# Per-block step schedule for the end of the second sweep, parity-split reciprocal-root state, and a later place for the early aggregation products in each unit

A Trainium2 kernel in raw Bass, reviewed for correctness before it was run.

## The reference

~~~python
import numpy as np
import jax
import jax.numpy as jnp
def _softmax(x, axis=-1):
    return jax.nn.softmax(x, axis=axis)
def _gelu(x):
    return jax.nn.gelu(x, approximate=True)
def _silu(x):
    return jax.nn.silu(x)
def _sigmoid(x):
    return jax.nn.sigmoid(x)
def _layernorm(x, axis=-1, eps=1e-05):
    m = jnp.mean(x, axis=axis, keepdims=True)
    v = jnp.var(x, axis=axis, keepdims=True)
    return (x - m) / jnp.sqrt(v + eps)
def _scatter_add(tgt, idx, src, axis=0):
    return tgt.at[idx].add(src)
def _segment_sum(src, seg, n):
    return jax.ops.segment_sum(src, seg, n)
kernel_name = 'mk_adj_resnorm_d2_adj_r2_2e016f'
def setup_inputs(seed: int=0):
    np.random.seed(seed)
    _w = jnp.asarray
    def _rec_inputs():
        import jax
        import jax.numpy as jnp
        _gk = jax.random.key(seed)
        x = -0.0005207 + 1.001 * jax.random.normal(jax.random.fold_in(_gk, 1), (4096, 128), jnp.float32)
        _w = (1.0 + jnp.arange(4096, dtype=jnp.float32)) ** (-0.5)
        _w = _w / _w.mean()
        _pij = jnp.clip(0.00195312 * _w[:, None] * _w[None, :], 0.0, 1.0)
        _a = jax.random.uniform(jax.random.fold_in(_gk, 2), (4096, 4096)) < _pij
        _a = jnp.logical_or(_a, jnp.eye(4096, dtype=bool))
        _af = _a.astype(jnp.float32)
        _af = _af * jax.random.uniform(jax.random.fold_in(_gk, 3), (4096, 4096), jnp.float32, 0.05, 1)
        adj = _af
        return (x, adj)
    x, adj = _rec_inputs()
    def _L0_gnn_setup():
        import jax, jax.numpy as jnp
        import numpy as np
        N = 4096
        D = 128
        L = 3
        def _cxin_conv(x, a, eps, W, b):
            ax = a @ x
            h = ax + (1.0 + eps[0]) * ax
            for i in range(L):
                h = jax.nn.relu(h @ W[i].T + b[i])
            return h
        key = jax.random.key(seed)
        ks = jax.random.split(key, 8)
        s = 1.0 / np.sqrt(D)
        return {'x1': jax.random.normal(ks[0], (N, D), jnp.float32), 'x2': jax.random.normal(ks[1], (N, D), jnp.float32), 'G1': jax.random.uniform(ks[2], (N, N), jnp.float32), 'G2': jax.random.uniform(ks[3], (N, N), jnp.float32), 'eps1': jnp.zeros((1,), jnp.float32), 'eps2': jnp.zeros((1,), jnp.float32), 'W1': jax.random.normal(ks[4], (L, D, D), jnp.float32) * s, 'b1': jnp.zeros((L, D), jnp.float32), 'W2': jax.random.normal(ks[5], (L, D, D), jnp.float32) * s, 'b2': jnp.zeros((L, D), jnp.float32), 'Wm': jax.random.normal(ks[6], (D, 2 * D), jnp.float32) * (1.0 / np.sqrt(2 * D)), 'bm': jnp.zeros((D,), jnp.float32)}
    _L0_gnn_all = _L0_gnn_setup()
    _L0_gnn_in = {k: v for k, v in _L0_gnn_all.items() if k in ('x2', 'eps1', 'eps2', 'W1', 'b1', 'W2', 'b2', 'Wm', 'bm')}
    del _L0_gnn_all
    def _L1_gnn_setup():
        import jax, jax.numpy as jnp
        import numpy as np
        N = 4096
        F_IN = 128
        F_OUT = 128
        key = jax.random.key(seed)
        k1, k2, k3 = jax.random.split(key, 3)
        H = jax.random.normal(k1, (N, F_IN), dtype=jnp.float32)
        A_tilde = jax.random.uniform(k2, (N, N), dtype=jnp.float32)
        limit = np.sqrt(6.0 / (F_IN + F_OUT)).astype(np.float32)
        W = jax.random.uniform(k3, (F_IN, F_OUT), dtype=jnp.float32, minval=-limit, maxval=limit)
        return {'H': H, 'A_tilde': A_tilde, 'W': W}
    _L1_gnn_all = _L1_gnn_setup()
    _L1_gnn_in = {k: v for k, v in _L1_gnn_all.items() if k in ('W',)}
    del _L1_gnn_all
    return {'x': x, 'adj': adj, 'L0_gnn_x2': _L0_gnn_in['x2'], 'L0_gnn_eps1': _L0_gnn_in['eps1'], 'L0_gnn_eps2': _L0_gnn_in['eps2'], 'L0_gnn_W1': _L0_gnn_in['W1'], 'L0_gnn_b1': _L0_gnn_in['b1'], 'L0_gnn_W2': _L0_gnn_in['W2'], 'L0_gnn_b2': _L0_gnn_in['b2'], 'L0_gnn_Wm': _L0_gnn_in['Wm'], 'L0_gnn_bm': _L0_gnn_in['bm'], 'L1_gnn_W': _L1_gnn_in['W']}
def reference(x, adj, L0_gnn_x2, L0_gnn_eps1, L0_gnn_eps2, L0_gnn_W1, L0_gnn_b1, L0_gnn_W2, L0_gnn_b2, L0_gnn_Wm, L0_gnn_bm, L1_gnn_W):
    import jax
    import jax.numpy as jnp
    def _L0_gnn_ref(x1, x2, G1, G2, eps1, eps2, W1, b1, W2, b2, Wm, bm):
        import jax, jax.numpy as jnp
        import numpy as np
        N = 4096
        D = 128
        L = 3
        def _cxin_conv(x, a, eps, W, b):
            ax = a @ x
            h = ax + (1.0 + eps[0]) * ax
            for i in range(L):
                h = jax.nn.relu(h @ W[i].T + b[i])
            return h
        out1 = _cxin_conv(x1, G1, eps1, W1, b1)
        out2 = _cxin_conv(x2, G2, eps2, W2, b2)
        merged = jnp.concatenate((out1, out2), axis=1)
        return merged @ Wm.T + bm
    def _L1_gnn_ref(H, A_tilde, W):
        import jax, jax.numpy as jnp
        import numpy as np
        N = 4096
        F_IN = 128
        F_OUT = 128
        d_inv_sqrt = jnp.sum(A_tilde, axis=1) ** (-0.5)
        A_norm = d_inv_sqrt[:, None] * A_tilde * d_inv_sqrt[None, :]
        H_next = A_norm @ H @ W
        return jax.nn.relu(H_next)
    x = _layernorm(x + _L0_gnn_ref(x, L0_gnn_x2, adj, adj, L0_gnn_eps1, L0_gnn_eps2, L0_gnn_W1, L0_gnn_b1, L0_gnn_W2, L0_gnn_b2, L0_gnn_Wm, L0_gnn_bm), axis=-1)
    x = _layernorm(x + _L1_gnn_ref(x, adj, L1_gnn_W), axis=-1)
    return x
_drawn_inputs = setup_inputs
def setup_inputs(seed=0):
    import zlib
    import numpy as np
    out = dict(_drawn_inputs(seed))
    spreads = {'L0_gnn_b1': (0.0, 0.1), 'L0_gnn_b2': (0.0, 0.1), 'L0_gnn_bm': (0.0, 0.1)}
    factors = {}
    for name, (base, spread) in spreads.items():
        noise = np.random.default_rng([zlib.crc32(name.encode()), seed]).standard_normal(out[name].shape)
        drawn = base * np.exp(spread * noise) if base else spread * noise
        out[name] = jnp.asarray(drawn.astype(out[name].dtype))
    for name, factor in factors.items():
        out[name] = (out[name] * factor).astype(out[name].dtype)
    return out
~~~

## The kernel before

This version passed the check below.

~~~python
import concourse.bass as bass
from concourse import mybir
F32 = mybir.dt.float32
F32R = mybir.dt.float32r
ALU = mybir.AluOpType
ACT = mybir.ActivationFunctionType
P = 128
N = 4096
D = 128
BLOCK = 512
NB = N // BLOCK
JT = BLOCK // P
UT = 2
UNIT = UT * BLOCK
UPC = JT // UT
UPB = NB * UPC
LAYERS = 3
LN_EPS = 1e-5
EARLY = 2
ORDER = list(range(NB - 1, NB - 1 - EARLY, -1)) + list(range(NB - EARLY))
POS = {b: k for k, b in enumerate(ORDER)}
HB = NB - EARLY
RAW_SLOTS = 8
SPLIT_SLOTS = 4
SWEEP2 = [(i, [b for b in range(min(i, HB), NB)]) for i in range(NB)]
UNITS2 = [(i, b, u) for i, blocks in SWEEP2 for b in blocks for u in range(UPC)]
N1 = NB * UPB
FIRST = [min(m for m, x in enumerate(UNITS2) if x[0] == i) for i in range(NB)]
LAST = [max(m for m, x in enumerate(UNITS2) if x[0] == i) for i in range(NB)]
AGG_LAG, OUT_LAG, RELU_LAG, ADD_LAG, STATS_LAG, MOMENTS_LAG = 4, 4, 8, 10, 11, 12
SQRT_LAG, ROOT_LAG, RSTD_LAG, NORM_LAG = 14, 15, 16, 18
STEPS2 = len(UNITS2) + NORM_LAG + 1
PAIRS = NB // 2
SPLIT2 = [(pair, br) for pair in (3, 0, 1) for br in range(2)] + \
    [(None, s) for s in range(SPLIT_SLOTS)] + [(2, br) for br in range(2)]
SPLIT2_SLOTS = len(SPLIT2)
FREED_BY = [max(POS[2 * pair], POS[2 * pair + 1]) * UPC + UPC - 1 if pair is not None
            else UPB - SPLIT_SLOTS + s for pair, s in SPLIT2]
PRE = 6
PRE_AFTER = {FREED_BY[m] + SPLIT_SLOTS: [q for q in range(PRE) if FREED_BY[q] == FREED_BY[m]]
             for m in range(PRE)}
N7 = (NB - 1) * UPB
TAIL = []
for u in range(UPB):
    TAIL += [("turn", u)] + [("sweep2", m) for m in PRE_AFTER.get(u, [])]
TAIL += [("sweep2", m) for m in range(PRE, len(UNITS2))]
AT_TURN = {u: N7 + k for k, (kind, u) in enumerate(TAIL) if kind == "turn"}
AT_SWEEP2 = {m: N7 + k for k, (kind, m) in enumerate(TAIL) if kind == "sweep2"}
W_LAYER = [[(3 * br + l) * D for l in range(LAYERS)] for br in range(2)]
W_MERGE = [6 * D, 7 * D]
W_GCN = 8 * D
B_LAYER = [[3 * br + l for l in range(LAYERS)] for br in range(2)]
TURNS = (NB - 2) // 2
HID_STEPS = 2 * (LAYERS + 1)
MLP_STEPS = 2 * LAYERS
def build(nc, adj, x1, x2, weights, biases, eps, bm, out):
    from contextlib import ExitStack
    with ExitStack() as ctx:
        def sb(name, shape, dt=F32):
            return ctx.enter_context(nc.sbuf_tensor(name, shape, dt))
        def bank(name):
            return ctx.enter_context(nc.psum_tensor(name, [P, BLOCK], F32))
        def sem(name):
            return ctx.enter_context(nc.semaphore(name))
        x_hi = [sb(f"x{br}_hi", [P, NB * BLOCK], F32R) for br in range(2)]
        x_lo = [sb(f"x{br}_lo", [P, NB * BLOCK], F32R) for br in range(2)]
        hs_hi = sb("hs_hi", [P, NB * BLOCK], F32R)
        hs_lo = sb("hs_lo", [P, NB * BLOCK], F32R)
        res = sb("res", [P, NB * BLOCK])
        part = sb("part", [P, NB * BLOCK])
        raw = sb("raw", [P, RAW_SLOTS * UNIT])
        a_hi = sb("a_hi", [P, SPLIT_SLOTS * UNIT], F32R)
        a_lo = sb("a_lo", [P, SPLIT_SLOTS * UNIT], F32R)
        rowacc = sb("rowacc", [P, UNIT])
        rowsum = sb("rowsum", [P, BLOCK])
        hid = [sb(f"hid{br}", [P, BLOCK]) for br in range(2)]
        wts = sb("wts", [P, 9 * D])
        bias = sb("bias", [P, 6])
        gain = sb("gain", [P, 2])
        bm_all = sb("bm_all", [P, D])
        ones = sb("ones", [P, 1])
        dinv = sb("dinv", [P, NB * JT])
        stats = [sb(f"stats{q}", [P, JT * 6]) for q in range(2)]
        meanvar = [sb(f"meanvar{q}", [P, JT * 2]) for q in range(2)]
        rstd = [sb(f"rstd{q}", [P, JT]) for q in range(2)]
        shift = [sb(f"shift{q}", [P, JT]) for q in range(2)]
        root = sb("root", [P, 3 * JT])
        dcur = sb("dcur", [P, JT])
        sum_bank = [[bank(f"sum{par}{br}") for br in range(2)] for par in range(2)]
        ah_bank = bank("ah")
        mlp_bank = [bank(f"mlp{br}") for br in range(2)]
        mix_bank = bank("mix")
        ah2_bank = [sum_bank[0][0], ah_bank]
        z_bank = [sum_bank[0][1], sum_bank[1][1]]
        s_x = [sem(f"x_loaded{k}") for k in range(NB)]
        s_xh = sem("x_hi_ready")
        s_xp = sem("x_parts_ready")
        s_res = sem("x_plus_bm")
        s_w = sem("weights_loaded")
        s_ones = sem("ones_ready")
        s_gain = sem("gain_ready")
        s_raw = [sem(f"raw_loaded{s}") for s in range(RAW_SLOTS)]
        s_hi = sem("a_hi_ready")
        s_lo = sem("a_lo_ready")
        s_used = sem("split_slots_free")
        s_acc = sem("rowacc_step")
        s_hid = sem("hidden_ready")
        s_mlp = sem("layer_done")
        s_deg = sem("degree_done")
        s_dinv = sem("dinv_ready")
        s_mix = sem("mix_done")
        s_ln = sem("ln_step")
        s_h = sem("h_ready")
        s_part = sem("part_saved")
        s_agg = sem("agg_ready")
        s_z = sem("z_done")
        s_relu = sem("relu_ready")
        s_ln2 = [sem(f"ln2_step{q}") for q in range(2)]
        s_root = sem("root_step")
        s_tick = sem("vector_tick")
        s_shift = sem("shift_ready")
        s_sqrt = sem("sqrt_done")
        s_fin = sem("result_ready")
        s_out = sem("last_stored")
        s_out_pool = sem("others_stored")
        block = ctx.enter_context(nc.Block())
        LN_STEPS = 6
        LN2_STEPS = 4
        ROOT_STEPS = 4
        def slot(n):
            return raw[:, (n % RAW_SLOTS) * UNIT:(n % RAW_SLOTS + 1) * UNIT]
        def split(s):
            return a_hi, a_lo, slice((s % SPLIT_SLOTS) * UNIT, (s % SPLIT_SLOTS + 1) * UNIT)
        def split2(m):
            pair, s = SPLIT2[m % SPLIT2_SLOTS]
            if pair is None:
                return split(s)
            return x_hi[s], x_lo[s], slice(pair * UNIT, (pair + 1) * UNIT)
        def free2(m):
            if m < SPLIT2_SLOTS:
                return SPLIT_SLOTS + N7 + FREED_BY[m] + 1
            return SPLIT_SLOTS + N1 + m - SPLIT2_SLOTS + 1
        def loads(n):
            return 16 * (n // RAW_SLOTS + 1)
        def cols(t, b, n=1):
            return t[:, b * BLOCK:(b + n) * BLOCK]
        def stage(k):
            return cols(part, k)
        @block.sync
        def _(sp):
            def load_x(k):
                sp.dma_start(cols(res, ORDER[k]), x1[ORDER[k]]).then_inc(s_x[k], 16)
                sp.dma_start(stage(k), x2[ORDER[k]]).then_inc(s_x[k], 16)
            load_x(0)
            for n in range(UPB):
                if n >= RAW_SLOTS:
                    sp.wait_ge(s_lo, n - RAW_SLOTS + 1)
                sp.dma_start(slot(n), adj[n]).then_inc(s_raw[n % RAW_SLOTS], 16)
                if n == 0:
                    load_x(1)
                if n == 4:
                    sp.dma_start(wts[:, :], weights).then_inc(s_w, 16)
                if n % UPC == UPC - 1 and n // UPC + 2 < NB:
                    load_x(n // UPC + 2)
            with sp.Fori(UPB // RAW_SLOTS, N7 // RAW_SLOTS) as turn:
                for s in range(RAW_SLOTS):
                    n = turn * RAW_SLOTS + s
                    sp.wait_ge(s_lo, turn * RAW_SLOTS + (s - RAW_SLOTS + 1))
                    sp.dma_start(slot(s), adj[bass.ds(n, 1)].rearrange("a p f -> p (a f)"))\
                      .then_inc(s_raw[s], 16)
            for n, (kind, k) in enumerate(TAIL, N7):
                if kind == "turn":
                    source = N7 + k
                else:
                    i, b, u = UNITS2[k]
                    source = i * UPB + POS[b] * UPC + u
                sp.wait_ge(s_lo, n - RAW_SLOTS + 1)
                sp.dma_start(slot(n), adj[source]).then_inc(s_raw[n % RAW_SLOTS], 16)
            sp.wait_ge(s_fin, NB)
            sp.dma_start(out[NB - 1], cols(res, NB - 1)).then_inc(s_out, 16)
            sp.wait_ge(s_out, 16)
        @block.gpsimd
        def _(pool):
            pool.memset(ones[:, :], 1.0).then_inc(s_ones, 1)
            pool.wait_ge(s_w, 64)
            pool.wait_ge(s_xp, 2 * NB)
            for b in range(NB):
                r = cols(res, b).rearrange("p (t d) -> p t d", d=D)
                pool.tensor_tensor(r, r, bm_all[:, None, :].to_broadcast([P, JT, D]),
                                   ALU.add).then_inc(s_res, 1)
            for i in range(NB - 1):
                pool.wait_ge(s_fin, i + 1)
                pool.dma_start(out[i], cols(res, i)).then_inc(s_out_pool, 16)
            pool.wait_ge(s_out_pool, 16 * (NB - 1))
        @block.scalar
        def _(act):
            act.dma_start(bias[:, :], biases).then_inc(s_w, 16)
            act.dma_start(bm_all[:, :], bm.to_broadcast([P, D])).then_inc(s_w, 16)
            act.dma_start(gain[:, :], eps.to_broadcast([P, 2])).then_inc(s_w, 16)
            def high(s, loaded, free, to):
                hi, _, c = to
                act.wait_ge(s_raw[s % RAW_SLOTS], loaded)
                act.wait_ge(s_used, free)
                nc.scalar.activation(hi[:, c], slot(s), ACT.Copy).then_inc(s_hi, 1)
            def high2(m):
                high(AT_SWEEP2[m], loads(AT_SWEEP2[m]), free2(m), split2(m))
            def sums_out(m, par):
                act.wait_ge(s_used, (m + 1) * UPB + SPLIT_SLOTS)
                for br in range(2):
                    nc.scalar.activation(hid[br][:, :], sum_bank[par][br][:, :], ACT.Identity,
                                         scale=gain[:, br:br + 1]).then_inc(s_hid, 1)
            def relus(m, l):
                for br in range(2):
                    act.wait_ge(s_mlp, m * MLP_STEPS + (2 * l + br + 1))
                    c = B_LAYER[br][l]
                    nc.scalar.activation(hid[br][:, :], mlp_bank[br][:, :], ACT.Relu,
                                         bias=bias[:, c:c + 1]).then_inc(s_hid, 1)
            def save_part(m):
                nc.scalar.activation(part[:, bass.ds(m * BLOCK, BLOCK)], ah_bank[:, :],
                                     ACT.Copy).then_inc(s_part, 1)
            def x_high(q):
                k, br = q // 2, q % 2
                act.wait_ge(s_x[k], 32)
                nc.scalar.activation(cols(x_hi[br], ORDER[k]), cols(res, ORDER[k]) if br == 0 else stage(k),
                                     ACT.Copy).then_inc(s_xh, 1)
            def block_turn(g, par, has_part=lambda step: step(), last=False):
                for u in range(UPB):
                    if last:
                        high(AT_TURN[u], loads(AT_TURN[u]), g * UPB + u + 1, split(u))
                        for m in PRE_AFTER.get(u, []):
                            high2(m)
                    else:
                        high(u, g * loads(UPB - 1) + loads(u), g * UPB + (u + 1), split(u))
                    if isinstance(g, int) and g == 0 and u + 2 < 2 * NB:
                        x_high(u + 2)
                    if isinstance(g, int) and g == 0:
                        continue
                    if u == 2:
                        sums_out(g - 1, 1 - par)
                    if u == 3:
                        relus(g - 1, 0)
                        square_root((g - 1) * 2)
                    if u == 4:
                        relus(g - 1, 1)
                        relus(g - 1, 2)
                        has_part(lambda: save_part(g - 1))
                    if u == 6:
                        square_root((g - 1) * 2 + 1)
            def square_root(call):
                act.wait_ge(s_root, call * ROOT_STEPS + 1)
                nc.scalar.activation(root[:, JT:2 * JT], root[:, 0:JT], ACT.Sqrt).then_inc(s_sqrt, 1)
            def not_first(step):
                with act.If(turn > 0):
                    step()
            act.sem_inc(s_part, 1)
            x_high(0)
            x_high(1)
            block_turn(0, 0)
            act.wait_ge(s_gain, 1)
            with act.Fori(0, TURNS) as turn:
                block_turn(turn * 2 + 1, 1, not_first)
                block_turn(turn * 2 + 2, 0)
            block_turn(NB - 1, 1, last=True)
            for m in range(PRE, STEPS2):
                if m < len(UNITS2):
                    high2(m)
                if m == PRE + 2:
                    sums_out(NB - 1, 1)
                    save_part(NB - 1)
                if m == PRE + 3:
                    relus(NB - 1, 0)
                    square_root((NB - 1) * 2)
                if m == PRE + 4:
                    relus(NB - 1, 1)
                    relus(NB - 1, 2)
                if m == PRE + 8:
                    square_root((NB - 1) * 2 + 1)
                for i in range(NB):
                    if LAST[i] + RELU_LAG == m:
                        act.wait_ge(s_z, i + 1)
                        if i >= 2:
                            act.wait_ge(s_ln2[i % 2], LN2_STEPS * (i // 2 - 1) + 1)
                        for t in range(JT):
                            o = (i % 2) * BLOCK + t * P
                            c = i * JT + t
                            ins = nc.scalar.activation(rowacc[:, o:o + D], z_bank[i % 2][:, t * D:(t + 1) * D],
                                                       ACT.Relu, scale=dinv[:, c:c + 1])
                        ins.then_inc(s_relu, 1)
                    if LAST[i] + SQRT_LAG == m:
                        square_root(2 * NB + i)
                    if LAST[i] + NORM_LAG == m:
                        act.wait_ge(s_shift, i + 1)
                        for t in range(JT):
                            r = res[:, i * BLOCK + t * D:i * BLOCK + (t + 1) * D]
                            ins = nc.scalar.activation(r, r, ACT.Identity, bias=shift[i % 2][:, t:t + 1],
                                                       scale=rstd[i % 2][:, t:t + 1])
                        ins.then_inc(s_fin, 1)
        @block.vector
        def _(dve):
            def x_low(q):
                k, br = q // 2, q % 2
                dve.wait_ge(s_xh, q + 1)
                nc.vector.tensor_tensor(cols(x_lo[br], ORDER[k]), cols(res, ORDER[k]) if br == 0 else stage(k),
                                        cols(x_hi[br], ORDER[k]).bitcast(F32), ALU.subtract).then_inc(s_xp, 1)
            def low(n, s, to):
                hi, lo, c = to
                dve.wait_ge(s_hi, n + 1)
                nc.vector.tensor_tensor(lo[:, c], slot(s), hi[:, c].bitcast(F32),
                                        ALU.subtract).then_inc(s_lo, 1)
            def low2(m):
                n = AT_SWEEP2[m]
                dve.wait_ge(s_raw[n % RAW_SLOTS], loads(n))
                low(n, n, split2(m))
            value, sroot, fix = root[:, 0:JT], root[:, JT:2 * JT], root[:, 2 * JT:3 * JT]
            def invert(call, r):
                base = call * ROOT_STEPS + 1
                dve.wait_ge(s_sqrt, call + 1)
                nc.vector.reciprocal(r, sroot).then_inc(s_root, 1)
                dve.wait_ge(s_root, base + 1)
                nc.vector.tensor_tensor(fix, r, r, ALU.mult).then_inc(s_root, 1)
            def newton(call, r, done):
                base = call * ROOT_STEPS + 1
                dve.wait_ge(s_root, base + 2)
                nc.vector.scalar_tensor_tensor(out=fix, in0=fix, scalar=-0.5, in1=value,
                                               op0=ALU.mult, op1=ALU.mult).then_inc(s_root, 1)
                dve.wait_ge(s_root, base + 3)
                nc.vector.scalar_tensor_tensor(out=r, in0=fix, scalar=1.5, in1=r,
                                               op0=ALU.add, op1=ALU.mult).then_inc(done, 1)
            def degree_value(m):
                dve.wait_ge(s_deg, m + 1)
                nc.vector.tensor_copy(value, mix_bank[:, 0:JT]).then_inc(s_root, 1)
            def degree(m):
                invert(m * 2, dcur[:, :])
                newton(m * 2, dcur[:, :], s_dinv)
                dve.wait_ge(s_dinv, 2 * m + 1)
                nc.vector.tensor_copy(dinv[:, bass.ds(m * JT, JT)], dcur[:, :]).then_inc(s_dinv, 1)
            def statistics(r, s, base, q=0):
                dve.wait_ge(s, base + 1)
                dve.sem_inc(s_tick)
                for t in range(JT):
                    ins = nc.vector.bn_stats(stats[q][:, 6 * t:6 * t + 6], r(t))
                ins.then_inc(s, 1)
            def moments(s, base, q=0):
                dve.wait_ge(s, base + 2)
                dve.sem_inc(s_tick)
                for t in range(JT):
                    ins = nc.vector.bn_aggr(meanvar[q][:, 2 * t:2 * t + 2], stats[q][:, 6 * t:6 * t + 6])
                ins.then_inc(s, 1)
                dve.wait_ge(s, base + 3)
                nc.vector.tensor_scalar(value, meanvar[q][:, 1:2 * JT:2], LN_EPS, None, ALU.add)\
                  .then_inc(s_root, 1)
            def h_rows(m):
                return lambda t: res[:, bass.ds(m * BLOCK + t * D, D)]
            def h_add(m):
                dve.wait_ge(s_mix, m + 1)
                dve.wait_ge(s_res, NB)
                r = res[:, bass.ds(m * BLOCK, BLOCK)]
                nc.vector.tensor_tensor(r, mix_bank[:, :], r, ALU.add).then_inc(s_ln, 1)
            def h_normalise(m):
                r = h_rows(m)
                dve.wait_ge(s_ln, m * LN_STEPS + 4)
                for t in range(JT):
                    ins = nc.vector.tensor_scalar(r(t), r(t), meanvar[0][:, 2 * t:2 * t + 1],
                                                  rstd[0][:, t:t + 1], ALU.subtract, ALU.mult)
                ins.then_inc(s_ln, 1)
            def h_high(m):
                r = h_rows(m)
                dve.wait_ge(s_ln, m * LN_STEPS + 5)
                for t in range(JT):
                    ins = nc.vector.tensor_scalar(hs_hi[:, bass.ds(m * BLOCK + t * D, D)], r(t),
                                                  dcur[:, t:t + 1], None, ALU.mult)
                ins.then_inc(s_ln, 1)
            def h_low(m):
                r = h_rows(m)
                dve.wait_ge(s_ln, m * LN_STEPS + 6)
                for t in range(JT):
                    c = bass.ds(m * BLOCK + t * D, D)
                    ins = nc.vector.scalar_tensor_tensor(
                        out=hs_lo[:, c], in0=r(t), scalar=dcur[:, t:t + 1], in1=hs_hi[:, c].bitcast(F32),
                        op0=ALU.mult, op1=ALU.subtract)
                ins.then_inc(s_h, 1)
            def make_h(m):
                base = m * LN_STEPS
                h_add(m)
                statistics(h_rows(m), s_ln, base)
                moments(s_ln, base)
                invert(m * 2 + 1, rstd[0][:, :])
                newton(m * 2 + 1, rstd[0][:, :], s_ln)
                h_normalise(m)
                h_high(m)
                h_low(m)
            ACC_STEPS = UPB + 1
            def block_turn(g, last=False):
                for u in range(UPB):
                    n = AT_TURN[u] if last else g * UPB + u
                    s = n if last else u
                    dve.wait_ge(s_raw[s % RAW_SLOTS], loads(s) if last else g * loads(UPB - 1) + loads(u))
                    if u == 0:
                        if not isinstance(g, int) or g > 0:
                            dve.wait_ge(s_acc, g * ACC_STEPS)
                        nc.vector.tensor_copy(rowacc[:, :], slot(s)).then_inc(s_acc, 1)
                    else:
                        dve.wait_ge(s_acc, g * ACC_STEPS + u)
                        nc.vector.tensor_tensor(rowacc[:, :], rowacc[:, :], slot(s), ALU.add)\
                          .then_inc(s_acc, 1)
                    if u == UPB - 1:
                        dve.wait_ge(s_acc, g * ACC_STEPS + UPB)
                        nc.vector.tensor_tensor(rowsum[:, :], rowacc[:, 0:BLOCK], rowacc[:, BLOCK:UNIT],
                                                ALU.add).then_inc(s_acc, 1)
                    low(n, s, split(u))
                    if last:
                        for m in PRE_AFTER.get(u, []):
                            low2(m)
                    if isinstance(g, int) and g == 0:
                        if u + 2 < 2 * NB:
                            x_low(u + 2)
                        continue
                    if u == 3:
                        degree_value(g - 1)
                    if u == 4:
                        degree(g - 1)
                    if u == 5:
                        make_h(g - 1)
            x_low(0)
            x_low(1)
            block_turn(0)
            dve.wait_ge(s_w, 64)
            nc.vector.tensor_scalar(gain[:, :], gain[:, :], 1.0, 1.0, ALU.add, ALU.add).then_inc(s_gain, 1)
            with dve.Fori(0, TURNS) as turn:
                block_turn(turn * 2 + 1)
                block_turn(turn * 2 + 2)
            block_turn(NB - 1, last=True)
            def aggregate(i):
                dve.wait_ge(s_used, SPLIT_SLOTS + N1 + LAST[i] + 1)
                if i >= 2:
                    dve.wait_ge(s_z, i - 1)
                if i == 0:
                    nc.vector.tensor_copy(hid[0][:, :], ah2_bank[0][:, :]).then_inc(s_agg, 1)
                else:
                    dve.wait_ge(s_part, i + 1)
                    nc.vector.tensor_tensor(hid[i % 2][:, :], ah2_bank[i % 2][:, :], cols(part, i),
                                            ALU.add).then_inc(s_agg, 1)
            def result(i):
                return lambda t: res[:, i * BLOCK + t * D:i * BLOCK + (t + 1) * D]
            h = NB - 1
            for m in range(PRE, STEPS2):
                if m < len(UNITS2):
                    low2(m)
                if m == PRE + 3:
                    degree_value(NB - 1)
                if m == PRE + 4:
                    degree(NB - 1)
                if m == PRE + 5:
                    h_add(h)
                if m == PRE + 6:
                    statistics(h_rows(h), s_ln, h * LN_STEPS)
                if m == PRE + 7:
                    moments(s_ln, h * LN_STEPS)
                if m == PRE + 8:
                    invert(h * 2 + 1, rstd[0][:, :])
                if m == PRE + 9:
                    newton(h * 2 + 1, rstd[0][:, :], s_ln)
                if m == PRE + 10:
                    h_normalise(h)
                if m == PRE + 11:
                    h_high(h)
                if m == PRE + 12:
                    h_low(h)
                for i in range(NB):
                    q, base = i % 2, LN2_STEPS * (i // 2)
                    lag = m - LAST[i]
                    if lag == AGG_LAG:
                        aggregate(i)
                    if lag == ADD_LAG:
                        dve.wait_ge(s_relu, i + 1)
                        o = (i % 2) * BLOCK
                        nc.vector.tensor_tensor(cols(res, i), rowacc[:, o:o + BLOCK], cols(res, i), ALU.add)\
                          .then_inc(s_ln2[q], 1)
                    if lag == STATS_LAG:
                        statistics(result(i), s_ln2[q], base, q)
                    if lag == MOMENTS_LAG:
                        moments(s_ln2[q], base, q)
                    if lag == ROOT_LAG:
                        if i >= 2:
                            dve.wait_ge(s_fin, i - 1)
                        invert(2 * NB + i, rstd[q][:, :])
                    if lag == RSTD_LAG:
                        newton(2 * NB + i, rstd[q][:, :], s_ln2[q])
                        dve.wait_ge(s_ln2[q], base + 4)
                        nc.vector.scalar_tensor_tensor(out=shift[q][:, :], in0=meanvar[q][:, 0:2 * JT:2], scalar=-1.0,
                                                       in1=rstd[q][:, :], op0=ALU.mult, op1=ALU.mult)\
                          .then_inc(s_shift, 1)
        @block.tensor
        def _(pe):
            pe.sem_inc(s_used, SPLIT_SLOTS)
            def product(acc, w_hi, w_lo, j, at, half, first, last, open_end=False):
                hi, lo, c = at
                wc = slice(j * P, (j + 1) * P)
                ac = slice(c.start + half * BLOCK, c.start + (half + 1) * BLOCK)
                nc.tensor.matmul(acc[:, :], w_hi[:, wc], hi[:, ac], start=first, stop=False,
                                 skip_group_check=open_end)
                nc.tensor.matmul(acc[:, :], w_hi[:, wc], lo[:, ac], start=False, stop=False,
                                 skip_group_check=open_end)
                return nc.tensor.matmul(acc[:, :], w_lo[:, wc], hi[:, ac], start=False, stop=last,
                                        skip_group_check=open_end)
            def degree(m):
                for t in range(JT):
                    mm = nc.tensor.matmul(mix_bank[:, t:t + 1], rowsum[:, t * P:(t + 1) * P], ones[:, :],
                                          start=True, stop=True)
                mm.then_inc(s_deg, 1)
            def layer(m, l):
                for br in range(2):
                    pe.wait_ge(s_hid, m * HID_STEPS + (2 * l + br + 1))
                    c = W_LAYER[br][l]
                    nc.tensor.matmul(mlp_bank[br][:, :], wts[:, c:c + D], hid[br][:, :],
                                     start=True, stop=True).then_inc(s_mlp, 1)
            def merge(m):
                pe.wait_ge(s_hid, (m + 1) * HID_STEPS)
                pe.wait_ge(s_dinv, 2 * m + 2)
                for t in range(JT):
                    for br in range(2):
                        mm = nc.tensor.matmul(mix_bank[:, t * D:(t + 1) * D], hid[br][:, t * P:(t + 1) * P],
                                              wts[:, W_MERGE[br]:W_MERGE[br] + D],
                                              start=(br == 0), stop=(br == 1))
                mm.then_inc(s_mix, 1)
            MLP_AT = {0: lambda m: degree(m), 1: lambda m: layer(m, 0), 2: lambda m: layer(m, 1),
                      3: lambda m: layer(m, 2), 4: lambda m: merge(m)}
            def block_turn(g, par, h_ready, last=False):
                for u in range(UPB):
                    k, b = u // UPC, ORDER[u // UPC]
                    j0 = b * JT + (u % UPC) * UT
                    if u % UPC == 0:
                        pe.wait_ge(s_xp, 2 * k + 2)
                    pe.wait_ge(s_lo, AT_TURN[u] + 1 if last else g * UPB + (u + 1))
                    def products_h():
                        pe.wait_ge(s_h, b + 1)
                        if b == 0 and u % UPC == 0:
                            pe.wait_ge(s_part, g)
                        for half in range(UT):
                            product(ah_bank, hs_hi, hs_lo, j0 + half, split(u), half,
                                    b == 0 and u % UPC == 0 and half == 0,
                                    u % UPC == UPC - 1 and half == UT - 1, open_end=True)
                    if b < HB:
                        h_ready(b, products_h)
                    for half in range(UT):
                        for br in range(2):
                            mm = product(sum_bank[par][br], x_hi[br], x_lo[br], j0 + half, split(u), half,
                                         u == 0 and half == 0, u == UPB - 1 and half == UT - 1)
                        if half == UT - 1:
                            mm.then_inc(s_used, 1)
                        if u * UT + half in MLP_AT and not (isinstance(g, int) and g == 0):
                            MLP_AT[u * UT + half](g - 1)
            def in_turn(first):
                def h_ready(b, step):
                    least = (b - first) // 2
                    if least < 0:
                        step()
                    else:
                        with pe.If(turn > least):
                            step()
                return h_ready
            block_turn(0, 0, lambda b, step: None)
            pe.wait_ge(s_ones, 1)
            pe.wait_ge(s_w, 64)
            with pe.Fori(0, TURNS) as turn:
                block_turn(turn * 2 + 1, 1, in_turn(1))
                block_turn(turn * 2 + 2, 0, in_turn(2))
            block_turn(NB - 1, 1, lambda b, step: step(), last=True)
            def out_product(i):
                pe.wait_ge(s_agg, i + 1)
                if i >= 2:
                    pe.wait_ge(s_relu, i - 1)
                for t in range(JT):
                    mm = nc.tensor.matmul(z_bank[i % 2][:, t * D:(t + 1) * D], hid[i % 2][:, t * P:(t + 1) * P],
                                          wts[:, W_GCN:W_GCN + D], start=True, stop=True)
                mm.then_inc(s_z, 1)
            for m, (i, b, u) in enumerate(UNITS2):
                j0 = b * JT + u * UT
                if m == FIRST[i]:
                    if i == 1:
                        pe.wait_ge(s_part, NB)
                    if i >= 2:
                        pe.wait_ge(s_agg, i - 1)
                pe.wait_ge(s_h, b + 1)
                pe.wait_ge(s_lo, AT_SWEEP2[m] + 1)
                for half in range(UT):
                    mm = product(ah2_bank[i % 2], hs_hi, hs_lo, j0 + half, split2(m), half,
                                 m == FIRST[i] and half == 0, m == LAST[i] and half == UT - 1)
                    if half == UT - 1:
                        mm.then_inc(s_used, 1)
                    if m * UT + half in MLP_AT:
                        MLP_AT[m * UT + half](NB - 1)
                for q in range(NB):
                    if LAST[q] + OUT_LAG == m:
                        out_product(q)
            for q in range(NB):
                if LAST[q] + OUT_LAG >= len(UNITS2):
                    out_product(q)
def kernel(x, adj, L0_gnn_x2, L0_gnn_eps1, L0_gnn_eps2, L0_gnn_W1, L0_gnn_b1, L0_gnn_W2, L0_gnn_b2,
           L0_gnn_Wm, L0_gnn_bm, L1_gnn_W):
    import numpy as np
    import concourse.bacc as bacc
    from concourse.bass_utils import run_bass_kernel_spmd
    def c(a):
        return np.ascontiguousarray(np.asarray(a))
    def by_tile(a):
        return c(np.asarray(a).reshape(NB, JT, P, D).transpose(0, 2, 1, 3).reshape(NB, P, BLOCK))
    a = np.asarray(adj).reshape(NB, BLOCK, NB, UPC, UT, P)[:, :, ORDER]
    units = c(a.transpose(0, 2, 3, 5, 4, 1).reshape(N1, P, UNIT))
    w1, w2, wm = np.asarray(L0_gnn_W1), np.asarray(L0_gnn_W2), np.asarray(L0_gnn_Wm)
    weights = c(np.concatenate([*(w.T for w in w1), *(w.T for w in w2), wm[:, :D].T, wm[:, D:].T,
                                np.asarray(L1_gnn_W)], axis=1))
    arrays = {
        "adj": units, "x1": by_tile(x), "x2": by_tile(L0_gnn_x2), "weights": weights,
        "biases": c(np.concatenate([np.asarray(L0_gnn_b1).T, np.asarray(L0_gnn_b2).T], axis=1)),
        "eps": c(np.concatenate([np.asarray(L0_gnn_eps1), np.asarray(L0_gnn_eps2)])[None, :]),
        "bm": c(np.asarray(L0_gnn_bm)[None, :]),
    }
    nc = bacc.Bacc("TRN2", target_bir_lowering=False, num_devices=1)
    args = [nc.dram_tensor(name, a.shape, F32, kind="ExternalInput").ap() for name, a in arrays.items()]
    args.append(nc.dram_tensor("out", (NB, P, BLOCK), F32, kind="ExternalOutput").ap())
    build(nc, *args)
    r = run_bass_kernel_spmd(nc, [arrays], core_ids=[0])
    out = r.results[0]["out"]
    return np.ascontiguousarray(out.reshape(NB, P, JT, D).transpose(0, 2, 1, 3).reshape(N, D))
~~~

## The change

The change shortens the tail of the kernel. The single set of lags for the second sweep's epilogue becomes a table per row block, so the last three blocks run their aggregate, ReLU, layer norm and store steps closer together. To let neighbouring blocks overlap, the square-root scratch `root` and its semaphores `s_root` and `s_sqrt` are split by block parity, and `end_root` gives each block its call number and parity. In the first sweep the tensor engine now issues most of a unit's sum products before it waits for `s_h`, so the wait for a fresh hidden block is partly covered.

~~~diff
--- before.py
+++ after.py
@@ -26,11 +26,15 @@
 UNITS2 = [(i, b, u) for i, blocks in SWEEP2 for b in blocks for u in range(UPC)]
 N1 = NB * UPB
 FIRST = [min(m for m, x in enumerate(UNITS2) if x[0] == i) for i in range(NB)]
 LAST = [max(m for m, x in enumerate(UNITS2) if x[0] == i) for i in range(NB)]
-AGG_LAG, OUT_LAG, RELU_LAG, ADD_LAG, STATS_LAG, MOMENTS_LAG = 4, 4, 8, 10, 11, 12
-SQRT_LAG, ROOT_LAG, RSTD_LAG, NORM_LAG = 14, 15, 16, 18
-STEPS2 = len(UNITS2) + NORM_LAG + 1
+STEP_NAMES = ("aggregate", "out", "relu", "add", "stats", "moments", "sqrt", "root", "rstd", "norm")
+LAGS = {i: (4, 4, 8, 10, 11, 12, 14, 15, 16, 18) for i in range(NB)}
+LAGS[NB - 3] = (4, 4, 7, 8, 9, 10, 11, 11, 12, 13)
+LAGS[NB - 2] = (4, 4, 6, 7, 8, 9, 10, 11, 12, 13)
+LAGS[NB - 1] = (1, 1, 3, 5, 6, 7, 8, 9, 10, 11)
+STEP_AT = {i: {name: LAST[i] + lag for name, lag in zip(STEP_NAMES, LAGS[i])} for i in range(NB)}
+STEPS2 = max(at["norm"] for at in STEP_AT.values()) + 1
 PAIRS = NB // 2
 SPLIT2 = [(pair, br) for pair in (3, 0, 1) for br in range(2)] + \
     [(None, s) for s in range(SPLIT_SLOTS)] + [(2, br) for br in range(2)]
 SPLIT2_SLOTS = len(SPLIT2)
@@ -83,9 +87,9 @@
         stats = [sb(f"stats{q}", [P, JT * 6]) for q in range(2)]
         meanvar = [sb(f"meanvar{q}", [P, JT * 2]) for q in range(2)]
         rstd = [sb(f"rstd{q}", [P, JT]) for q in range(2)]
         shift = [sb(f"shift{q}", [P, JT]) for q in range(2)]
-        root = sb("root", [P, 3 * JT])
+        root = [sb(f"root{q}", [P, 3 * JT]) for q in range(2)]
         dcur = sb("dcur", [P, JT])
         sum_bank = [[bank(f"sum{par}{br}") for br in range(2)] for par in range(2)]
         ah_bank = bank("ah")
         mlp_bank = [bank(f"mlp{br}") for br in range(2)]
@@ -115,19 +119,21 @@
         s_agg = sem("agg_ready")
         s_z = sem("z_done")
         s_relu = sem("relu_ready")
         s_ln2 = [sem(f"ln2_step{q}") for q in range(2)]
-        s_root = sem("root_step")
+        s_root = [sem(f"root_step{q}") for q in range(2)]
         s_tick = sem("vector_tick")
         s_shift = sem("shift_ready")
-        s_sqrt = sem("sqrt_done")
+        s_sqrt = [sem(f"sqrt_done{q}") for q in range(2)]
         s_fin = sem("result_ready")
         s_out = sem("last_stored")
         s_out_pool = sem("others_stored")
         block = ctx.enter_context(nc.Block())
         LN_STEPS = 6
         LN2_STEPS = 4
         ROOT_STEPS = 4
+        def end_root(i):
+            return (2 * NB, 0)[i % 2] + i // 2, i % 2
         def slot(n):
             return raw[:, (n % RAW_SLOTS) * UNIT:(n % RAW_SLOTS + 1) * UNIT]
         def split(s):
             return a_hi, a_lo, slice((s % SPLIT_SLOTS) * UNIT, (s % SPLIT_SLOTS + 1) * UNIT)
@@ -245,11 +251,11 @@
                         relus(g - 1, 2)
                         has_part(lambda: save_part(g - 1))
                     if u == 6:
                         square_root((g - 1) * 2 + 1)
-            def square_root(call):
-                act.wait_ge(s_root, call * ROOT_STEPS + 1)
-                nc.scalar.activation(root[:, JT:2 * JT], root[:, 0:JT], ACT.Sqrt).then_inc(s_sqrt, 1)
+            def square_root(call, q=0):
+                act.wait_ge(s_root[q], call * ROOT_STEPS + 1)
+                nc.scalar.activation(root[q][:, JT:2 * JT], root[q][:, 0:JT], ACT.Sqrt).then_inc(s_sqrt[q], 1)
             def not_first(step):
                 with act.If(turn > 0):
                     step()
             act.sem_inc(s_part, 1)
@@ -275,9 +281,10 @@
                     relus(NB - 1, 2)
                 if m == PRE + 8:
                     square_root((NB - 1) * 2 + 1)
                 for i in range(NB):
-                    if LAST[i] + RELU_LAG == m:
+                    at = STEP_AT[i]
+                    if at["relu"] == m:
                         act.wait_ge(s_z, i + 1)
                         if i >= 2:
                             act.wait_ge(s_ln2[i % 2], LN2_STEPS * (i // 2 - 1) + 1)
                         for t in range(JT):
@@ -285,11 +292,11 @@
                             c = i * JT + t
                             ins = nc.scalar.activation(rowacc[:, o:o + D], z_bank[i % 2][:, t * D:(t + 1) * D],
                                                        ACT.Relu, scale=dinv[:, c:c + 1])
                         ins.then_inc(s_relu, 1)
-                    if LAST[i] + SQRT_LAG == m:
-                        square_root(2 * NB + i)
-                    if LAST[i] + NORM_LAG == m:
+                    if at["sqrt"] == m:
+                        square_root(*end_root(i))
+                    if at["norm"] == m:
                         act.wait_ge(s_shift, i + 1)
                         for t in range(JT):
                             r = res[:, i * BLOCK + t * D:i * BLOCK + (t + 1) * D]
                             ins = nc.scalar.activation(r, r, ACT.Identity, bias=shift[i % 2][:, t:t + 1],
@@ -310,29 +317,31 @@
             def low2(m):
                 n = AT_SWEEP2[m]
                 dve.wait_ge(s_raw[n % RAW_SLOTS], loads(n))
                 low(n, n, split2(m))
-            value, sroot, fix = root[:, 0:JT], root[:, JT:2 * JT], root[:, 2 * JT:3 * JT]
-            def invert(call, r):
+            value = [root[q][:, 0:JT] for q in range(2)]
+            sroot = [root[q][:, JT:2 * JT] for q in range(2)]
+            fix = [root[q][:, 2 * JT:3 * JT] for q in range(2)]
+            def invert(r, call, q=0):
                 base = call * ROOT_STEPS + 1
-                dve.wait_ge(s_sqrt, call + 1)
-                nc.vector.reciprocal(r, sroot).then_inc(s_root, 1)
-                dve.wait_ge(s_root, base + 1)
-                nc.vector.tensor_tensor(fix, r, r, ALU.mult).then_inc(s_root, 1)
-            def newton(call, r, done):
+                dve.wait_ge(s_sqrt[q], call + 1)
+                nc.vector.reciprocal(r, sroot[q]).then_inc(s_root[q], 1)
+                dve.wait_ge(s_root[q], base + 1)
+                nc.vector.tensor_tensor(fix[q], r, r, ALU.mult).then_inc(s_root[q], 1)
+            def newton(r, done, call, q=0):
                 base = call * ROOT_STEPS + 1
-                dve.wait_ge(s_root, base + 2)
-                nc.vector.scalar_tensor_tensor(out=fix, in0=fix, scalar=-0.5, in1=value,
-                                               op0=ALU.mult, op1=ALU.mult).then_inc(s_root, 1)
-                dve.wait_ge(s_root, base + 3)
-                nc.vector.scalar_tensor_tensor(out=r, in0=fix, scalar=1.5, in1=r,
+                dve.wait_ge(s_root[q], base + 2)
+                nc.vector.scalar_tensor_tensor(out=fix[q], in0=fix[q], scalar=-0.5, in1=value[q],
+                                               op0=ALU.mult, op1=ALU.mult).then_inc(s_root[q], 1)
+                dve.wait_ge(s_root[q], base + 3)
+                nc.vector.scalar_tensor_tensor(out=r, in0=fix[q], scalar=1.5, in1=r,
                                                op0=ALU.add, op1=ALU.mult).then_inc(done, 1)
             def degree_value(m):
                 dve.wait_ge(s_deg, m + 1)
-                nc.vector.tensor_copy(value, mix_bank[:, 0:JT]).then_inc(s_root, 1)
+                nc.vector.tensor_copy(value[0], mix_bank[:, 0:JT]).then_inc(s_root[0], 1)
             def degree(m):
-                invert(m * 2, dcur[:, :])
-                newton(m * 2, dcur[:, :], s_dinv)
+                invert(dcur[:, :], m * 2)
+                newton(dcur[:, :], s_dinv, m * 2)
                 dve.wait_ge(s_dinv, 2 * m + 1)
                 nc.vector.tensor_copy(dinv[:, bass.ds(m * JT, JT)], dcur[:, :]).then_inc(s_dinv, 1)
             def statistics(r, s, base, q=0):
                 dve.wait_ge(s, base + 1)
@@ -346,10 +355,10 @@
                 for t in range(JT):
                     ins = nc.vector.bn_aggr(meanvar[q][:, 2 * t:2 * t + 2], stats[q][:, 6 * t:6 * t + 6])
                 ins.then_inc(s, 1)
                 dve.wait_ge(s, base + 3)
-                nc.vector.tensor_scalar(value, meanvar[q][:, 1:2 * JT:2], LN_EPS, None, ALU.add)\
-                  .then_inc(s_root, 1)
+                nc.vector.tensor_scalar(value[q], meanvar[q][:, 1:2 * JT:2], LN_EPS, None, ALU.add)\
+                  .then_inc(s_root[q], 1)
             def h_rows(m):
                 return lambda t: res[:, bass.ds(m * BLOCK + t * D, D)]
             def h_add(m):
                 dve.wait_ge(s_mix, m + 1)
@@ -383,10 +392,10 @@
                 base = m * LN_STEPS
                 h_add(m)
                 statistics(h_rows(m), s_ln, base)
                 moments(s_ln, base)
-                invert(m * 2 + 1, rstd[0][:, :])
-                newton(m * 2 + 1, rstd[0][:, :], s_ln)
+                invert(rstd[0][:, :], m * 2 + 1)
+                newton(rstd[0][:, :], s_ln, m * 2 + 1)
                 h_normalise(m)
                 h_high(m)
                 h_low(m)
             ACC_STEPS = UPB + 1
@@ -456,37 +465,37 @@
                     statistics(h_rows(h), s_ln, h * LN_STEPS)
                 if m == PRE + 7:
                     moments(s_ln, h * LN_STEPS)
                 if m == PRE + 8:
-                    invert(h * 2 + 1, rstd[0][:, :])
+                    invert(rstd[0][:, :], h * 2 + 1)
                 if m == PRE + 9:
-                    newton(h * 2 + 1, rstd[0][:, :], s_ln)
+                    newton(rstd[0][:, :], s_ln, h * 2 + 1)
                 if m == PRE + 10:
                     h_normalise(h)
                 if m == PRE + 11:
                     h_high(h)
                 if m == PRE + 12:
                     h_low(h)
                 for i in range(NB):
                     q, base = i % 2, LN2_STEPS * (i // 2)
-                    lag = m - LAST[i]
-                    if lag == AGG_LAG:
+                    at = STEP_AT[i]
+                    if at["aggregate"] == m:
                         aggregate(i)
-                    if lag == ADD_LAG:
+                    if at["add"] == m:
                         dve.wait_ge(s_relu, i + 1)
                         o = (i % 2) * BLOCK
                         nc.vector.tensor_tensor(cols(res, i), rowacc[:, o:o + BLOCK], cols(res, i), ALU.add)\
                           .then_inc(s_ln2[q], 1)
-                    if lag == STATS_LAG:
+                    if at["stats"] == m:
                         statistics(result(i), s_ln2[q], base, q)
-                    if lag == MOMENTS_LAG:
+                    if at["moments"] == m:
                         moments(s_ln2[q], base, q)
-                    if lag == ROOT_LAG:
+                    if at["root"] == m:
                         if i >= 2:
                             dve.wait_ge(s_fin, i - 1)
-                        invert(2 * NB + i, rstd[q][:, :])
-                    if lag == RSTD_LAG:
-                        newton(2 * NB + i, rstd[q][:, :], s_ln2[q])
+                        invert(rstd[q][:, :], *end_root(i))
+                    if at["rstd"] == m:
+                        newton(rstd[q][:, :], s_ln2[q], *end_root(i))
                         dve.wait_ge(s_ln2[q], base + 4)
                         nc.vector.scalar_tensor_tensor(out=shift[q][:, :], in0=meanvar[q][:, 0:2 * JT:2], scalar=-1.0,
                                                        in1=rstd[q][:, :], op0=ALU.mult, op1=ALU.mult)\
                           .then_inc(s_shift, 1)
@@ -539,12 +548,12 @@
                         for half in range(UT):
                             product(ah_bank, hs_hi, hs_lo, j0 + half, split(u), half,
                                     b == 0 and u % UPC == 0 and half == 0,
                                     u % UPC == UPC - 1 and half == UT - 1, open_end=True)
-                    if b < HB:
-                        h_ready(b, products_h)
                     for half in range(UT):
                         for br in range(2):
+                            if b < HB and half == UT - 1 and br == 1:
+                                h_ready(b, products_h)
                             mm = product(sum_bank[par][br], x_hi[br], x_lo[br], j0 + half, split(u), half,
                                          u == 0 and half == 0, u == UPB - 1 and half == UT - 1)
                         if half == UT - 1:
                             mm.then_inc(s_used, 1)
@@ -590,12 +599,12 @@
                         mm.then_inc(s_used, 1)
                     if m * UT + half in MLP_AT:
                         MLP_AT[m * UT + half](NB - 1)
                 for q in range(NB):
-                    if LAST[q] + OUT_LAG == m:
+                    if STEP_AT[q]["out"] == m:
                         out_product(q)
             for q in range(NB):
-                if LAST[q] + OUT_LAG >= len(UNITS2):
+                if STEP_AT[q]["out"] >= len(UNITS2):
                     out_product(q)
 def kernel(x, adj, L0_gnn_x2, L0_gnn_eps1, L0_gnn_eps2, L0_gnn_W1, L0_gnn_b1, L0_gnn_W2, L0_gnn_b2,
            L0_gnn_Wm, L0_gnn_bm, L1_gnn_W):
     import numpy as np
~~~

## The check

The check is the build for the chip, then a run in the instruction-level simulator with its race detector on. The run must end, and the outputs must be finite and agree with the reference within bounds. The ways it can end:

A. it passes
B. a data race: two accesses to the same memory (SBUF, PSUM or DRAM) that nothing orders, a PSUM bank conflict among them
C. a semaphore race: a wait that different increments can meet, or an increment or clear that is not ordered with a wait and can change what the wait sees
D. deadlock or hang: instructions wait on each other for ever, whether the build finds the cycle, the simulator stops, or the run times out
E. NaN or inf turns up in an output or on the way
F. wrong values: finite, but they differ from the reference by more than the check allows
G. a read of memory that was never written or still holds another tile's data, or an access out of bounds
H. the build refuses the kernel: no space, an operand or instruction that the hardware rules do not allow, or a check of the builder such as low-precision accumulation
I. the chip stops the program with an error

## The review, before the run

**Schedule with numbers.** `LAST` is [15, 29, 41, 51, 59, 65, 69, 73] and `STEPS2` is 85, so every step is emitted. After unit 72:
- ScalarE: relu5, high2(73), sqrt4, relu6, sqrt5, relu7, norm4, norm5, sqrt6, sqrt7, norm6, norm7.
- VectorE: low2(73), add5, agg6, root4, stats5, agg7, rstd4, moments5, root5, add6, rstd5, stats6, moments6, add7, stats7, root6, moments7, rstd6, root7, rstd7.

**Deadlock.**
- relu5 now precedes high2(73). It needs z5, issued at PE unit 69, which needs agg5 at VectorE step 69. None of these needs unit 73.
- out_product(6) needs agg6, which follows low2(73) and add5; add5 needs only relu5.
- sqrt5 and root5 share step 76, but moments5 is at 75 and needs nothing later than sqrt4 on ScalarE.
- relu7 needs agg7 (74) and add5. add7 (78) needs relu7 (76).
- root6 needs sqrt6 and `s_fin` ≥ 5 (norm4). root7 needs `s_fin` ≥ 6 (norm5). Both norms come earlier on ScalarE.
- No cycle found.

**`root`, `s_root`, `s_sqrt`.**
- Parity 0 has calls 0–15 from the first sweep, then 16–19 for blocks 0, 2, 4, 6. Parity 1 has calls 0–3 for blocks 1, 3, 5, 7.
- Each call adds four to `s_root[q]`. Block 0 therefore waits for 65, which its moments step supplies after 64. Block 1 waits for 1.
- `value[0]` is rewritten by moments6 at 78, after rstd4 at 75. `value[1]` is rewritten by moments7 at 80, after rstd5 at 77.
- The ScalarE read of the old value is closed by `dve.wait_ge(s_sqrt[q], call + 1)`.
- Each semaphore has one incrementing engine. The reordered arguments of `invert` and `newton` match at all call sites.

**`s_ln2`.** Each block adds four. add6 (76) follows rstd4 (75), so it is increment 13 on parity 0. add7 (78) follows rstd5 (77), so it is 13 on parity 1. The waits `base + 1` to `base + 4` keep their meaning. relu6 and relu7 wait for 9, which is add4 or add5, so `rowacc` has been read.

**`rstd`, `shift`, `meanvar`.** norm, relu and rstd all stay in block order, so `s_fin`, `s_relu` and `s_shift` still count blocks. `dve.wait_ge(s_fin, i - 1)` protects `rstd` and `shift`. The `meanvar` rewrite for block i+2 comes after stats(i+2) has waited for add(i+2), which VectorE issues after shift(i).

**PSUM in the second sweep.** agg(i) waits for `s_used` through `LAST[i]`, and the next write to that `ah2_bank` waits for `s_agg`. `z_bank` reuse waits for `s_relu`. `hid` reuse waits for `s_z`. Block 7's out product is at step 74, so the trailing PE loop issues it once.

**Moved products.**
- `products_h` sits before the last sum product of the unit. The matmul that carries `s_used` still follows every read of the split slot and every write to `ah_bank`.
- `save_part` stays behind `sums_out`'s wait on that count.
- The inner `half` is local to `products_h`.
- The interleaved accumulation groups are in different banks, so a start in `ah_bank` cannot clear the sum banks' bits. They already interleaved across units before.
- The `s_h` wait only moves later, so the PE does more before it blocks. Units 0–2, which carry the MLP matmuls, hold blocks 7 and 6 and have no early products.

**Space.** The tensors before take 212,516 bytes per partition, or 212,672 if each is padded to 32. The new `root` adds 48 or 64. The Trainium skill's SBUF page gives about 208 KiB usable, which is 212,992. That leaves 256 bytes in the padded case. Two more semaphores bring the kernel's own to 48.

**Numerics.** The order of additions within each bank is unchanged, and the root arithmetic is the same.

**Least trust:** the SBUF margin, since a few builder constants also need room; after it, the compressed tail of blocks 5 to 7.

A 90%, B 3%, C 1%, D 2%, E 0.5%, F 1%, G 0.5%, H 2%, I 0%.

Forecast: A.

## The result

The version passed the check.

## An earlier try

An earlier version of this change failed with a data race:

~~~text
RaceCondition: Single-core race (core 0)
READ(rstd1) without proper synchronization with prior op WRITE(rstd1) which is DVE instruction #719, but this READ is only synchronized with DVE instructions through #718.
Prior Instruction I-2507 : DVE TensorScalarPtr wait:S[root_step1]>=12 out=[dt.float32@rstd1_set:[[4, 128], [1, 4]]] in=[dt.float32@root1_set+8:[[12, 128], [1, 4]], 1.5, dt.float32@rstd1_set:[[4, 128], [1, 4]]] op0=AluOpType.add reverse0=False op1=AluOpType.mult reverse1=False apply_transpose=False is_tensor_scalar_addr=False is_scalar_tensor_tensor=True is_tensor_tensor_scan=False negate_second_output=False  update:S[ln2_step1]++1
Current Instruction I-2509 : DVE TensorScalarPtr wait:S[ln2_step1]>=12 out=[dt.float32@shift1_set:[[4, 128], [1, 4]]] in=[dt.float32@meanvar1_set:[[8, 128], [2, 4]], -1, dt.float32@rstd1_set:[[4, 128], [1, 4]]] op0=AluOpType.mult reverse0=False op1=AluOpType.mult reverse1=False apply_transpose=False is_tensor_scalar_addr=False is_scalar_tensor_tensor=True is_tensor_tensor_scan=False negate_second_output=False  update:S[shift_ready]++1
~~~

From that version to this one:

~~~diff
--- before.py
+++ after.py
@@ -29,9 +29,9 @@
 LAST = [max(m for m, x in enumerate(UNITS2) if x[0] == i) for i in range(NB)]
 STEP_NAMES = ("aggregate", "out", "relu", "add", "stats", "moments", "sqrt", "root", "rstd", "norm")
 LAGS = {i: (4, 4, 8, 10, 11, 12, 14, 15, 16, 18) for i in range(NB)}
-LAGS[NB - 3] = (4, 4, 8, 9, 10, 11, 12, 13, 14, 15)
+LAGS[NB - 3] = (4, 4, 7, 8, 9, 10, 11, 11, 12, 13)
 LAGS[NB - 2] = (4, 4, 6, 7, 8, 9, 10, 11, 12, 13)
-LAGS[NB - 1] = (1, 1, 4, 5, 6, 7, 8, 9, 10, 11)
+LAGS[NB - 1] = (1, 1, 3, 5, 6, 7, 8, 9, 10, 11)
 STEP_AT = {i: {name: LAST[i] + lag for name, lag in zip(STEP_NAMES, LAGS[i])} for i in range(NB)}
 STEPS2 = max(at["norm"] for at in STEP_AT.values()) + 1
 PAIRS = NB // 2
~~~

## Why

**The count on `s_ln2[1]` decided it.** Blocks 5 and 7 share this semaphore, and each block adds four: add, stats, moments, newton. The first-sweep calls use `s_ln`, so blocks 1 and 3 have brought `s_ln2[1]` to 8 before block 5 begins. With `base = 8`, block 5's `shift` instruction waits by `dve.wait_ge(s_ln2[q], base + 4)`, which is 12. That wait means "newton is done" only if block 7's add cannot add its one before newton does.

In the earlier try, `LAGS[NB - 3]` put block 5's rstd at 65 + 14 = 79, and `LAGS[NB - 1]` put block 7's add at 73 + 5 = 78. The VectorE order was therefore moments5 (11), add7 (12), newton5 (13). The wait for 12 could be met by add7 while newton5 was still writing `rstd1`.

That is the printed race: both instructions carry `rstd1`, the reader has `wait:S[ln2_step1]>=12`, and it is synchronized only through #718 while the writer is #719. The writer's `wait:S[root_step1]>=12` identifies block 5, because `end_root(5)` is call 2 and 2·4 + 1 + 3 = 12.

The passing version puts rstd5 at 65 + 12 = 77 and leaves add7 at 78. Newton5 is again increment 12 and add7 is 13. On parity 0, rstd4 is at 75 and add6 at 76. Each pair is one schedule step apart, and the order is set by the VectorE program; in a shared step the loop over `i` would still issue the lower block first.

**The parity split of `root`.** moments7 is at step 80 and rstd6 at step 81. With a single `root`, moments7 would overwrite `value` before `newton` for block 6 read it. That combination was not run. With the split, moments6 (78) follows rstd4 (75) and moments7 (80) follows rstd5 (77). `s_root[0]` enters block 0 at 64 after sixteen first-sweep calls, and `square_root` for `end_root(0)` waits for 65. `s_root[1]` starts at 0 and block 1 waits for 1.

**`rstd` and `shift` reuse.** `dve.wait_ge(s_fin, i - 1)` before `invert` makes block i wait until norm(i−2) is done. Norm4 is at 77 and norm5 at 78 on ScalarE, ahead of sqrt6 and sqrt7. Norm4 needs shift4 (step 75) and norm5 needs shift5 (step 77), both ahead of root6 on VectorE. No wait points back.

**The moved `products_h`.** It is issued before the last `product` of the unit, the one that carries `mm.then_inc(s_used, 1)`. Matmuls complete in program order, as the Trainium skill's TensorE page states. The count therefore still covers every read of the split slot and every write to `ah_bank`. Placing the call after that increment would release the slot with reads still to come (not run).

**Not settled.** The difference between the tries also moves block 7's relu from 77 to 76 and shifts block 5's other steps from relu to norm. No run isolates these. The order of rstd5 and add7 explains the printed race by itself. No timing is shown.

## On a chip

No chip run is shown, so nothing shown tells whether the tail is shorter there or how the float32r split products round on silicon. The Sqrt table is inexact on a chip: the skill's ScalarE page gives up to 58 ULP measured over [1,2) on trn2. The code follows it with one Newton step, but how closely the simulator models that table is not shown.

## The review in hindsight

The forecast was right. The deciding step was the line on `s_ln2`: "add7 (78) follows rstd5 (77), so it is 13 on parity 1." The earlier try failed on exactly that order, with add7 at 78 and rstd5 at 79. The review reached it from the lag table and `LAST` alone, and the full VectorE order it listed holds when recomputed.

One real flaw is the ranking. The review named the SBUF margin as the place to trust least, with the compressed tail second, though its own sum showed the tensors fit. The two `s_ln2` orders, each one step apart in a hand-written table, were filed as an ordinary safe check, without noting that two more steps of delay in rstd would make `base + 4` reachable by another block's add. It also checked the parity split's counts and the rewrites of `value` but did not say why the split is needed, namely that moments7 now runs before rstd6.

## What to carry to other kernels

When work items share a counting semaphore and their schedules are compressed separately, list that semaphore's increments in engine order and give each its number. A wait at `base + 4` for "my fourth step" is sound only if no later item's first step can come before that fourth step. In-order issue on one engine, TensorE's matmuls apart, does not repair a miscounted wait: the race above was between two VectorE instructions that followed each other. Record the margin in steps and the order within a shared step, since a change of a step or two in a lag table can turn a pass into a race.
